# A change to a kernel

A Trainium2 kernel in Tile for eight cores. Each change is traced through the code before it is run; then its result is given, and at the end why.

## The inputs

From the reference program:

~~~python
kernel_name = 'mk_macaron_d1_jaxref_r4_055775'
_drawn_inputs = setup_float32
def setup_float32(seed: int=0):
    np.random.seed(seed)
    _w = jnp.asarray
    def _L0_attn_setup():
        import jax, jax.numpy as jnp
        import numpy as np
        D_MODEL = 256
        D_STATE = 16
        D_CONV = 4
        EXPAND = 2
        D_INNER = D_MODEL * EXPAND
        B_SZ = 2
        SEQ = 1024
        key = jax.random.key(0)
        ks = jax.random.split(key, 11)
        rn = lambda i, shape, scale=1.0: jax.random.normal(ks[i], shape, jnp.float32) * scale
        return {'x': rn(0, (B_SZ, SEQ, D_MODEL)), 'W_in': rn(1, (D_MODEL, D_INNER), D_MODEL ** (-0.5)), 'b_in': rn(2, (D_INNER,), 0.01), 'conv_w': rn(3, (D_INNER, 1, D_CONV), 0.1), 'conv_b': rn(4, (D_INNER,), 0.01), 'A': rn(5, (D_STATE, D_STATE), 0.1), 'Bp': rn(6, (D_STATE,)), 'Cp': rn(7, (D_STATE,)), 'Dp': rn(8, (1,)), 'W_out': rn(9, (D_INNER, D_MODEL), D_INNER ** (-0.5)), 'b_out': rn(10, (D_MODEL,), 0.01)}
    _L0_attn_in = _L0_attn_setup()
    def _L0_ffn_setup():
        import jax, jax.numpy as jnp
        import numpy as np
        B, S, H, F, E = (1, 512, 256, 512, 8)
        def _swiglu(x, wg, wu, wd):
            return jax.nn.silu(x @ wg.T) * (x @ wu.T) @ wd.T
        key = jax.random.key(0)
        ks = jax.random.split(key, 8)
        sc = 1.0 / np.sqrt(H)
        scf = 1.0 / np.sqrt(F)
        return {'hidden_states': jax.random.normal(ks[0], (B, S, H), jnp.float32), 'gate_w': jax.random.normal(ks[1], (E, H), jnp.float32) * sc, 'shared_gate': jax.random.normal(ks[2], (F, H), jnp.float32) * sc, 'shared_up': jax.random.normal(ks[3], (F, H), jnp.float32) * sc, 'shared_down': jax.random.normal(ks[4], (H, F), jnp.float32) * scf, 'r_gate': jax.random.normal(ks[5], (E, F, H), jnp.float32) * sc, 'r_up': jax.random.normal(ks[6], (E, F, H), jnp.float32) * sc, 'r_down': jax.random.normal(ks[7], (E, H, F), jnp.float32) * scf}
    _L0_ffn_in = _L0_ffn_setup()
    _d = {'L0_attn_x': _L0_attn_in['x'], 'L0_attn_W_in': _L0_attn_in['W_in'], 'L0_attn_b_in': _L0_attn_in['b_in'], 'L0_attn_conv_w': _L0_attn_in['conv_w'], 'L0_attn_conv_b': _L0_attn_in['conv_b'], 'L0_attn_A': _L0_attn_in['A'], 'L0_attn_Bp': _L0_attn_in['Bp'], 'L0_attn_Cp': _L0_attn_in['Cp'], 'L0_attn_Dp': _L0_attn_in['Dp'], 'L0_attn_W_out': _L0_attn_in['W_out'], 'L0_attn_b_out': _L0_attn_in['b_out'], 'L0_ffn_gate_w': _L0_ffn_in['gate_w'], 'L0_ffn_shared_gate': _L0_ffn_in['shared_gate'], 'L0_ffn_shared_up': _L0_ffn_in['shared_up'], 'L0_ffn_shared_down': _L0_ffn_in['shared_down'], 'L0_ffn_r_gate': _L0_ffn_in['r_gate'], 'L0_ffn_r_up': _L0_ffn_in['r_up'], 'L0_ffn_r_down': _L0_ffn_in['r_down']}
    _x0 = _d['L0_attn_x']
    _d['L0_attn_x'] = jax.random.normal(jax.random.fold_in(jax.random.key(0), 1), (2, 2048, 256), dtype=_x0.dtype)
    del _x0
    return _d
def setup_float32(seed=0):
    import zlib
    import numpy as np
    out = dict(_drawn_inputs(seed))
    spreads = {}
    factors = {'L0_attn_b_in': 5.005, 'L0_attn_b_out': 4.562}
    for name, (base, spread) in spreads.items():
        noise = np.random.default_rng([zlib.crc32(name.encode()), seed]).standard_normal(out[name].shape)
        drawn = base * np.exp(spread * noise) if base else spread * noise
        out[name] = jnp.asarray(drawn.astype(out[name].dtype))
    for name, factor in factors.items():
        out[name] = (out[name] * factor).astype(out[name].dtype)
    return out
def setup_inputs():
    return {k: jnp.asarray(v).astype(jnp.bfloat16) for k, v in setup_float32(0).items()}
~~~

## The kernel

This version passes the check below.

~~~python
import numpy as np
from concourse import bass, mybir
from concourse.alu_op_type import AluOpType as ALU
from concourse.libnrt import PhysicalAddress, get_dma_mask_from_physical, logical_to_physical_core_id
F32 = mybir.dt.float32
BF = mybir.dt.bfloat16
F16 = mybir.dt.float16
BF_NP = mybir.dt.np(BF)
ACTF = mybir.ActivationFunctionType
AX = mybir.AxisListType
ALLCORES = ("core_a", "core_b", "hbm")
CAP = 32
def input_shard_spec():
    return {
        "L0_attn_x": ("core_a", ("core_b", "hbm"), None),
        "L0_ffn_r_gate": (ALLCORES, None, None),
        "L0_ffn_r_up": (ALLCORES, None, None),
        "L0_ffn_r_down": (ALLCORES, None, None),
    }
def _tables():
    sel = np.zeros((8, 16, 384), np.float32)
    sel1 = np.zeros((8, 128, 8), np.float32)
    for me in range(8):
        q = me % 4
        for d in (1, 2, 3):
            if q - d >= 0:
                for i in range(16):
                    sel[me, i, (d - 1) * 128 + (me - d) * 16 + i] = 1.0
            sel1[me, :, 3 + d] = 1.0 if q >= d else 0.0
        if q >= 1:
            for j in range(3):
                sel1[me, (me - 1) * 16 + j, j] = 1.0
    cf = np.zeros((128, 64), np.float32)
    p = np.arange(128)
    cf[:, 0] = 128 * (p // 16) + p % 16
    cf[:, 1] = cf[:, 0] + 16
    cf[:, 8:16] = 8 - np.arange(8)
    cf[:, 16:20] = -0.5
    cf[0:16, 32:48] = np.eye(16)
    cb = np.zeros((128, 416), np.float32)
    cb[:, 0:128] = np.eye(128)
    cb[:, 128:256] = np.triu(np.ones((128, 128)), 1)
    cb[:, 256:384] = 1.0
    cb[:, 384:416] = np.tile(128.0 * np.arange(8), 4)[None, :]
    cb = cb.astype(BF_NP)
    ch = np.zeros((128, 384), np.float16)
    ch[:, 0:256] = 128 * (np.arange(256) // 32) + np.arange(256) % 32
    ch[:, 256:384] = np.eye(128)
    u16 = lambda a: np.ascontiguousarray(a).view(np.uint16)
    t1 = np.concatenate([u16(cb[:, 0:128]), u16(cf)], axis=1)
    t2 = np.concatenate([u16(cb[:, 128:416]), u16(ch)], axis=1)
    return sel, sel1, t1, t2
def kernel(tc, ins, outs):
    nc = tc.nc
    x = ins["L0_attn_x"]
    out = outs[0]
    groups = [list(range(8))]
    sel_np, sel1_np, t1_np, t2_np = _tables()
    sel_d = nc.inline_tensor(sel_np, "sel_tab")
    sel1_d = nc.inline_tensor(sel1_np, "sel1_tab")
    t1_d = nc.inline_tensor(t1_np, "tab1")
    t2_d = nc.inline_tensor(t2_np, "tab2")
    idf_d = nc.inline_tensor(np.eye(128, dtype=np.float32), "idf_tab")
    scr = nc.dram_tensor("kscr", [128 * 640], BF)
    with (
        tc.sbuf_pool(name="per", bufs=1) as per,
        tc.sbuf_pool(name="wk", bufs=2) as wk,
        tc.psum_pool(name="ps", bufs=6) as psp,
        tc.psum_pool(name="pset", bufs=2) as pset,
    ):
        def psum(shape, dt=F32):
            return psp.tile(shape, dt, tag="ps", name="ps")
        def psum_s(shape, dt=F32):
            return pset.tile(shape, dt, tag="pset", name="pset")
        pid = nc.sync.partition_id()
        gw = per.tile([8, 256], BF, name="gw")
        nc.scalar.dma_start(gw[:], ins["L0_ffn_gate_w"][:, :])
        x0b = per.tile([128, 4, 256], BF, name="x0b")
        nc.sync.dma_start(x0b[:], x[0].rearrange("(i p) d -> p i d", p=128))
        tab1 = per.tile([128, 256], mybir.dt.uint16, name="tab1")
        nc.scalar.dma_start(tab1[:], t1_d[:, :])
        A0 = per.tile([16, 16], BF, name="A0")
        nc.sync.dma_start(A0[:], ins["L0_attn_A"][:, :])
        bc = per.tile([16, 2], BF, name="bc")
        nc.scalar.dma_start(bc[:, 0:1], ins["L0_attn_Bp"][:].unsqueeze(1))
        nc.sync.dma_start(bc[:, 1:2], ins["L0_attn_Cp"][:].unsqueeze(1))
        allo = per.tile([128, 2, 8, 512], BF, name="allo")
        nc.vector.memset(allo[:, 0], 0.0)
        nc.gpsimd.memset(allo[:, 1], 0.0)
        nat = {}
        def load_nat(nm, src, p_tiles, free, eng):
            t = per.tile([128, p_tiles, free], BF, name=nm)
            eng.dma_start(t[:], src.rearrange("(t p) f -> p t f", p=128))
            nat[nm] = t
        nc.scalar.preload_act_table_set("silu_and_others")
        load_nat("sg", ins["L0_ffn_shared_gate"][:], 4, 256, nc.scalar)
        load_nat("su", ins["L0_ffn_shared_up"][:], 4, 256, nc.sync)
        tab2 = per.tile([128, 672], mybir.dt.uint16, name="tab2")
        nc.scalar.dma_start(tab2[:], t2_d[:, :])
        load_nat("ng", ins["L0_ffn_r_gate"][0], 4, 256, nc.scalar)
        load_nat("nu", ins["L0_ffn_r_up"][0], 4, 256, nc.sync)
        load_nat("nd", ins["L0_ffn_r_down"][0], 2, 512, nc.scalar)
        load_nat("sd", ins["L0_ffn_shared_down"][:], 2, 512, nc.sync)
        load_nat("win", ins["L0_attn_W_in"][:], 2, 512, nc.sync)
        load_nat("wout", ins["L0_attn_W_out"][:], 4, 256, nc.sync)
        dp = per.tile([1, 512], BF, name="dp")
        nc.gpsimd.memset(dp[:, 1:512], 0.0)
        nc.sync.dma_start(dp[:, 0:1], ins["L0_attn_Dp"][:].unsqueeze(0))
        selt = per.tile([16, 384], F32, name="selt")
        nc.sync.dma_start(selt[:], sel_d[bass.ds(pid, 1)].rearrange("a i f -> (a i) f"))
        sel1t = per.tile([128, 8], F32, name="sel1t")
        nc.sync.dma_start(sel1t[:], sel1_d[bass.ds(pid, 1)].rearrange("a i f -> (a i) f"))
        idf = per.tile([128, 128], F32, name="idf")
        nc.sync.dma_start(idf[:], idf_d[:, :])
        cw = per.tile([128, 4, 4], BF, name="cw")
        nc.sync.dma_start(cw[:], ins["L0_attn_conv_w"][:].rearrange("(t p) o j -> p t (o j)", p=128))
        rows = per.tile([1, 256], BF, name="rows")
        nc.sync.dma_start(rows[:], ins["L0_attn_b_out"][:].unsqueeze(0))
        bor = rows[:]
        boc = per.tile([128, 2], BF, name="boc")
        cb = per.tile([128, 2, 4], BF, name="cb")
        with nc.allow_non_contiguous_dma(reason="small"):
            nc.sync.dma_start(cb[:, 0, :], ins["L0_attn_conv_b"][:].rearrange("(t p) -> p t", p=128))
            nc.sync.dma_start(cb[:, 1, :], ins["L0_attn_b_in"][:].rearrange("(t p) -> p t", p=128))
            nc.sync.dma_start(boc[:], ins["L0_attn_b_out"][:].rearrange("(t p) -> p t", p=128))
        ident = tab1[:, 0:128].bitcast(BF)
        cf = tab1[:, 128:256].bitcast(F32)
        cbt = tab2[:, 0:288].bitcast(BF)
        ch16 = tab2[:, 288:672].bitcast(F16)
        tri = cbt[:, 0:128]
        ones_b = cbt[:, 128:256]
        e128 = cbt[0:1, 256:288]
        iota = ch16[:, 0:256]
        ident16 = ch16[:, 256:384]
        tg = cf[:, 0:2]
        w8 = cf[:, 8:16]
        id16f = cf[0:16, 32:48]
        gsum = per.tile([8, 1], F32, name="gsum")
        nc.vector.reduce_sum(gsum[:], gw[:], AX.X)
        nc.vector.tensor_scalar(gsum[:], gsum[:], 1.0 / 256, None, ALU.mult)
        gwc = per.tile([8, 256], F32, name="gwc")
        nc.vector.tensor_scalar(gwc[:], gw[:], gsum[:], None, ALU.subtract)
        xr0 = per.tile([128, 2, 512], BF, name="xr0")
        for h in range(2):
            ps = psum([128, 2, 256], BF)
            for j in range(2):
                for k in range(2):
                    nc.tensor.transpose(ps[:, k, j * 128:(j + 1) * 128], x0b[:, 2 * h + j, k * 128:(k + 1) * 128], ident)
            (nc.vector.tensor_copy if h else nc.scalar.copy)(xr0[:, :, h * 256:(h + 1) * 256], ps[:])
        gps = psum([128, 2, 8])
        for k in range(2):
            nc.tensor.matmul(gps[:, k, :], gwc[:, k * 128:(k + 1) * 128], id16f[0:8, 0:8], start=True, stop=True)
        gwf = per.tile([128, 2, 8], F32, name="gwf")
        nc.vector.tensor_copy(gwf[:], gps[:])
        gwh = per.tile([128, 2, 16], BF, name="gwh")
        nc.vector.tensor_copy(gwh[:, :, 0:8], gwf[:])
        nc.vector.tensor_sub(gwh[:, :, 8:16], gwf[:], gwh[:, :, 0:8])
        def transpose_w(dst, src, src_tiles, free, eng):
            n = free // 128
            ps = psum([128, n, src_tiles * 128], BF)
            for t in range(src_tiles):
                for k in range(n):
                    nc.tensor.transpose(ps[:, k, t * 128:(t + 1) * 128], src[:, t, k * 128:(k + 1) * 128], ident)
            if eng is nc.scalar:
                nc.scalar.copy(dst, ps[:])
            else:
                nc.vector.tensor_copy(dst, ps[:])
        WG = per.tile([128, 2, 512], BF, name="WG")
        WU = per.tile([128, 2, 512], BF, name="WU")
        WD = per.tile([128, 4, 256], BF, name="WD")
        SG = per.tile([128, 2, 512], BF, name="SG")
        SU = per.tile([128, 2, 512], BF, name="SU")
        SD = per.tile([128, 4, 256], BF, name="SD")
        def stats(src, tiles):
            n = len(tiles)
            st = wk.tile([128, n, 6], F32, name="st%d" % n)
            mv = wk.tile([128, n, 2], F32, name="mv%d" % n)
            for j, i in enumerate(tiles):
                nc.vector.bn_stats(st[:, j, :], src(i))
                nc.vector.bn_aggr(mv[:, j, :], st[:, j, :])
            ve = wk.tile([128, n], F32, name="ve%d" % n)
            nc.vector.tensor_scalar(ve[:], mv[:, :, 1], 1e-5, None, ALU.add)
            rstd = wk.tile([128, n], F32, name="rstd%d" % n)
            nc.gpsimd.tensor_tensor(rstd[:], ve[:], cf[:, 16:16 + n], ALU.pow)
            return mv, rstd
        class Ffn:
            pass
        def ffn_state(tag):
            f = Ffn()
            f.tag = tag
            f.xh = wk.tile([128, 4, 256], BF, name="xh")
            f.xT = wk.tile([128, 2, 512], BF, name="xT")
            f.PT = wk.tile([128, 2, 4, 128], BF, name="PT", bufs=1)
            f.xr = []
            return f
        def normalise(f, src, tiles, mv, rstd, pool=False):
            n = len(tiles)
            nmr = wk.tile([128, n], F32, name="nmr%d" % n)
            nc.vector.scalar_tensor_tensor(nmr[:], mv[:, :, 0], -1.0, rstd[:], ALU.mult, ALU.mult)
            for j, i in enumerate(tiles):
                if i % 2 and pool:
                    nc.gpsimd.tensor_scalar(f.xh[:, i, :], src(i), rstd[:, j:j + 1], nmr[:, j:j + 1], ALU.mult, ALU.add)
                elif i % 2:
                    nc.scalar.activation(f.xh[:, i, :], src(i), ACTF.Identity, bias=nmr[:, j:j + 1], scale=rstd[:, j:j + 1])
                else:
                    nc.vector.tensor_scalar(f.xh[:, i, :], src(i), rstd[:, j:j + 1], nmr[:, j:j + 1], ALU.mult, ALU.add)
        def transposed(f, tiles):
            for h in range(tiles[0] // 2, tiles[-1] // 2 + 1):
                ps = psum([128, 2, 256], BF)
                for j in range(2):
                    for k in range(2):
                        nc.tensor.transpose(ps[:, k, j * 128:(j + 1) * 128], f.xh[:, 2 * h + j, k * 128:(k + 1) * 128], ident)
                nc.scalar.copy(f.xT[:, :, h * 256:(h + 1) * 256], ps[:])
        def route(tiles, lg, rstd):
            n = len(tiles)
            T_ = lambda nm, shape, dt=F32: wk.tile([128, *shape], dt, name="%s%d" % (nm, n))
            lgs = T_("lgs", [n, 8])
            nc.vector.reduce_sum(lgs[:], lg[:].rearrange("p n (two e) -> p n e two", two=2), AX.X)
            mx = T_("mx", [n])
            nc.vector.reduce_max(mx[:], lgs[:], AX.X)
            eq = T_("eq", [n, 8])
            nc.vector.tensor_tensor(eq[:], lgs[:], mx[:].unsqueeze(2).to_broadcast([128, n, 8]), ALU.is_equal)
            nc.vector.tensor_mul(eq[:], eq[:], w8.unsqueeze(1).to_broadcast([128, n, 8]))
            m2 = T_("m2", [n])
            nc.vector.reduce_max(m2[:], eq[:], AX.X)
            oh = T_("oh", [n, 8], BF)
            nc.vector.tensor_tensor(oh[:], eq[:], m2[:].unsqueeze(2).to_broadcast([128, n, 8]), ALU.is_equal)
            rk = psum([128, n * 8])
            nc.tensor.matmul(rk[:], ones_b[0:1, :], e128[:, 0:n * 8], start=True, stop=False)
            nc.tensor.matmul(rk[:], tri, oh[:].rearrange("p i e -> p (i e)"), start=False, stop=True)
            mr = T_("mr", [n])
            nc.vector.tensor_mul(mr[:], mx[:], rstd[:])
            sc = T_("sc", [n])
            nc.scalar.activation(sc[:], mr[:], ACTF.Tanh, scale=0.5)
            nc.vector.tensor_scalar(sc[:], sc[:], 0.5, 0.5, ALU.mult, ALU.add)
            t1 = T_("t1", [n, 8])
            nc.vector.tensor_mul(t1[:], rk[:].rearrange("p (i e) -> p i e", e=8), oh[:])
            pos = T_("pos", [n])
            nc.vector.reduce_sum(pos[:], t1[:], AX.X)
            return pos, sc
        def dispatch(f, tiles, pos, sc):
            for j0 in range(0, len(tiles), 2):
                h = tiles[j0] // 2
                P = wk.tile([128, 2, 256], BF, name="P")
                for j in range(2):
                    nc.vector.tensor_scalar(P[:, j, :], iota, pos[:, j0 + j:j0 + j + 1], sc[:, j0 + j:j0 + j + 1], ALU.is_equal, ALU.mult)
                xs = wk.tile([128, 8, 2, 2, 32], BF, name="xs")
                for k in range(2):
                    dps = psum([128, 2, 256])
                    for j in range(2):
                        nc.tensor.matmul(dps[:, j, :], f.xh[:, 2 * h + j, k * 128:(k + 1) * 128], P[:, j, :], start=True, stop=True)
                    o = xs[:, :, k]
                    s = dps[:].rearrange("p j (e s) -> p e j s", e=8)
                    if k:
                        nc.vector.tensor_copy(o, s)
                    else:
                        nc.scalar.copy(o, s)
                r = wk.tile([128, 8, 128], BF, name="xr")
                f.xr.append(r)
                with tc.collective(replica_groups=groups, shared_outs=[r[:]], sems=1, stream="x%d" % h) as cc:
                    inc = cc.remote_dma_broadcast_einops(r[:], xs[:].rearrange("p e k j s -> p e (k j s)"), remote_sem=cc.sems[0],
                                                         rearrange="R p S f -> S p R f")
                    cc.wait_inc(cc.sems[0], inc, acquire=[r[:]])
        def onehots(f, tiles, pos):
            n = len(tiles)
            posb = wk.tile([128, n, 128], F16, name="posb%d" % n)
            nc.scalar.copy(posb[:], pos[:].unsqueeze(2).to_broadcast([128, n, 128]))
            pb = psum([128, n, 128])
            for j in range(n):
                nc.tensor.matmul(pb[:, j, :], posb[:, j, :], ident16, start=True, stop=True)
            for sh in range(2):
                nc.vector.tensor_scalar(f.PT[:, sh, tiles[0]:tiles[-1] + 1, :], pb[:], tg[:, sh:sh + 1], None, ALU.is_equal)
        def ffn_body(f, emit, mid=None):
            hs = wk.tile([128, 4, 512], BF, name="hs", bufs=1)
            hE = [wk.tile([128, 4, 512], BF, name="hE%d" % h, bufs=1) for h in range(2)]
            def gated(G, U_, rhs, dst, fi):
                fs = slice(fi * 128, (fi + 1) * 128)
                g = psum([128, 512])
                u = psum([128, 512])
                for W, o in ((G, g), (U_, u)):
                    for k in range(2):
                        nc.tensor.matmul(o[:], W[:, k, fs], rhs(k), start=k == 0, stop=k == 1)
                sg = wk.tile([128, 512], BF, name="sg")
                nc.scalar.activation(sg[:], g[:], ACTF.Silu)
                nc.vector.tensor_mul(dst, sg[:], u[:])
            def xview(h):
                v = f.xr[h][:].rearrange("p c (k t s) -> p k t c s", k=2, t=4)
                return lambda k: v[:, k]
            for fi in range(4):
                gated(SG, SU, lambda k: f.xT[:, k, :], hs[:, fi, :], fi)
            if mid is not None:
                mid()
            yr = []
            def down(h):
                ys = wk.tile([128, 4, 256], BF, name="ys")
                for tp in range(2):
                    y = psum([128, 2, 256])
                    for tt in range(2):
                        t = tp * 2 + tt
                        for fi in range(4):
                            nc.tensor.matmul(y[:, tt, :], hE[h][:, fi, t * 128:(t + 1) * 128], WD[:, fi, :], start=fi == 0, stop=fi == 3)
                    nc.scalar.copy(ys[:, tp * 2:tp * 2 + 2, :], y[:])
                r = wk.tile([128, 4, 256], BF, name="yr")
                yr.append(r)
                with tc.collective(replica_groups=groups, shared_outs=[r[:]], sems=1, stream="y%d" % h) as cc:
                    inc = cc.remote_dma_broadcast_einops(r[:], ys[:], remote_sem=cc.sems[0], rearrange="R (S p) t f -> S (R p) t f")
                    cc.wait_inc(cc.sems[0], inc, acquire=[r[:]])
            accs = {}
            def shared_down(h):
                a = psum([128, 2, 256])
                accs[h] = a
                for j in range(2):
                    i = 2 * h + j
                    for fi in range(4):
                        nc.tensor.matmul(a[:, j, :], hs[:, fi, i * 128:(i + 1) * 128], SD[:, fi, :],
                                         start=fi == 0 and j == 0, stop=False, skip_group_check=True)
            def combine(h):
                for j in range(2):
                    i = 2 * h + j
                    for sh in range(2):
                        nc.tensor.matmul(accs[h][:, j, :], f.PT[:, sh, i, :], yr[h][:, j * 2 + sh, :],
                                         start=False, stop=sh == 1, skip_group_check=True)
                emit(h, accs[h])
            for fi in range(4):
                gated(WG, WU, xview(0), hE[0][:, fi, :], fi)
            gated(WG, WU, xview(1), hE[1][:, 0, :], 0)
            down(0)
            for fi in range(1, 4):
                gated(WG, WU, xview(1), hE[1][:, fi, :], fi)
            shared_down(0)
            combine(0)
            down(1)
            shared_down(1)
            combine(1)
        RQ = per.tile([16, 520], F32, name="RQ")
        RL, Q = RQ[:, 0:128], RQ[:, 128:256]
        RLb = per.tile([16, 516], BF, name="RLb")
        RLl = per.tile([16, 512], BF, name="RLl")
        pw = {}
        pw[1] = per.tile([16, 32], F32, name="PP1")
        nc.scalar.activation(pw[1][:, 0:16], A0[:], ACTF.Tanh)
        tps = psum_s([16, 16])
        nc.tensor.matmul(tps[:], pw[1][:, 0:16], id16f, start=True, stop=True)
        nc.vector.tensor_copy(pw[1][:, 16:32], tps[:])
        nc.vector.tensor_copy(RL[:, 0:1], bc[:, 1:2])
        nc.vector.tensor_copy(Q[:, 127:128], bc[:, 0:1])
        def power(a, b):
            np_ = psum_s([16, 32])
            nc.tensor.matmul(np_[:, 0:16], pw[a][:, 16:32], pw[b][:, 0:16], start=True, stop=True)
            nc.tensor.matmul(np_[:, 16:32], pw[b][:, 0:16], pw[a][:, 16:32], start=True, stop=True)
            pw[a + b] = per.tile([16, 32], F32, name="PP%d" % (a + b))
            nc.vector.tensor_copy(pw[a + b][:], np_[:])
        def doubling(m):
            power(m, m)
            r = psum_s([16, 2, 64])
            nc.tensor.matmul(r[:, 0, 0:m], pw[m][:, 0:16], RL[:, 0:m], start=True, stop=True)
            nc.tensor.matmul(r[:, 1, 0:m], pw[m][:, 16:32], Q[:, 128 - m:128], start=True, stop=True)
            gap = 256 - 3 * m
            nc.vector.tensor_copy(RQ[:, m:m + 2 * gap].rearrange("p (two x) -> p two x", two=2)[:, :, 0:m] if True
                                  else bass.AP(RQ.tensor, RQ[:, m:m + 1].offset, [[512, 16], [gap, 2], [1, m]]), r[:, :, 0:m])
        f1 = ffn_state("a")
        all4 = [0, 1, 2, 3]
        src0 = lambda i: x0b[:, i, :]
        mv, rstd = stats(src0, all4)
        lg = psum([128, 4, 16])
        for i in range(4):
            for k in range(2):
                nc.tensor.matmul(lg[:, i, :], xr0[:, k, i * 128:(i + 1) * 128], gwh[:, k, :], start=k == 0, stop=k == 1)
        pos, sc = route(all4, lg, rstd)
        transpose_w(SG[:], nat["sg"], 4, 256, nc.scalar)
        transpose_w(SU[:], nat["su"], 4, 256, nc.scalar)
        normalise(f1, src0, all4, mv, rstd, True)
        transposed(f1, all4)
        transpose_w(WG[:], nat["ng"], 4, 256, nc.scalar)
        dispatch(f1, all4, pos, sc)
        for m in (1, 2, 4, 8, 16, 32, 64):
            doubling(m)
        power(128, 128)
        power(256, 128)
        power(256, 256)
        power(512, 512)
        transpose_w(WU[:], nat["nu"], 4, 256, nc.scalar)
        transpose_w(WD[:], nat["nd"], 2, 512, nc.vector)
        transpose_w(SD[:], nat["sd"], 2, 512, nc.scalar)
        rl = psum_s([16, 512])
        nc.tensor.matmul(rl[:, 0:128], id16f, RL, start=True, stop=True)
        for m in (128, 256, 384):
            nc.tensor.matmul(rl[:, m:m + 128], pw[m][:, 0:16], RL, start=True, stop=True)
        nc.scalar.copy(RLb[:, 0:512], rl[:])
        nc.vector.tensor_sub(RLl[:], rl[:], RLb[:, 0:512])
        r = psum_s([16, 8])
        nc.tensor.matmul(r[:, 0:1], pw[512][:, 0:16], RL[:, 0:1], start=True, stop=True)
        nc.vector.tensor_copy(RLb[:, 512:513], r[:, 0:1])
        bpb = per.tile([16, 128], BF, name="bpb")
        nc.vector.tensor_copy(bpb[:], bc[:, 0:1].to_broadcast([16, 128]))
        kps = psum_s([128, 512])
        nc.tensor.matmul(kps[:], bpb[:], RLb[:, 0:512], start=True, stop=False)
        nc.tensor.matmul(kps[:], ones_b[0:1, :], dp[:], start=False, stop=False)
        nc.tensor.matmul(kps[:], bpb[:], RLl[:], start=False, stop=True)
        kb = per.tile([128, 640], BF, name="kb")
        nc.gpsimd.memset(kb[:, 0:128], 0.0)
        nc.scalar.copy(kb[:, 128:640], kps[:])
        nc.sync.dma_start(scr[:].rearrange("(p f) -> p f", p=128), kb[:])
        T = per.tile([128, 512], BF, name="T")
        skew = bass.AP(scr, 128, [[639, 128], [1, 512]])
        nc.sync.dma_start(T[:], skew)
        PW = per.tile([128, 4, 48], BF, name="PW")
        nc.vector.memset(PW[:], 0.0)
        qT = psum_s([128, 4, 16])
        for c in range(4):
            rhs = pw[128 * (3 - c)][:, 16:32] if c < 3 else id16f
            nc.tensor.matmul(qT[:, c, :], Q, rhs, start=True, stop=True)
            nc.vector.tensor_copy(PW[:, c, 32:35], T[:, 509 - 128 * c:512 - 128 * c])
        nc.vector.tensor_copy(PW[:, :, 0:16], qT[:])
        hs3 = per.tile([16, 4], F32, name="hs3")
        r = psum_s([16, 8])
        for c in range(4):
            nc.tensor.matmul(r[:, 0:1], PW[:, c, 0:16], ones_b[:, 0:1], start=c == 0, stop=c == 3)
        nc.vector.tensor_copy(hs3[:, 0:1], r[:, 0:1])
        for d in range(2):
            r = psum_s([16, 8])
            nc.tensor.matmul(r[:, 0:1], pw[512][:, 16:32], hs3[:, d:d + 1], start=True, stop=True)
            nc.vector.tensor_copy(hs3[:, d + 1:d + 2], r[:, 0:1])
        hm = per.tile([16, 2, 3], F32, name="hm")
        nc.vector.memset(hm[:], 0.0)
        nc.vector.tensor_mul(hm[:, 0, :], hs3[:, 0:3], sel1t[0:16, 4:7])
        nc.vector.tensor_mul(hm[:, 1, 0:2], hs3[:, 0:2], sel1t[0:16, 5:7])
        hq = per.tile([16, 2], F32, name="hq")
        nc.vector.reduce_sum(hq[:], hm[:], AX.X)
        hqb = per.tile([16, 2, 128], BF, name="hqb")
        nc.vector.tensor_copy(hqb[:], hq[:].unsqueeze(2).to_broadcast([16, 2, 128]))
        Sb = per.tile([128, 515], BF, name="Sb")
        sps = psum_s([128, 512])
        for c in range(4):
            nc.tensor.matmul(sps[:, c * 128:512], ones_b, T[:, 0:512 - c * 128], start=c == 0, stop=False, skip_group_check=True)
        nc.tensor.matmul(sps[:], hqb[:, 0, :], RLb[:, 1:513], start=False, stop=True, skip_group_check=True)
        nc.scalar.copy(Sb[:, 3:515], sps[:])
        sp2 = psum_s([128, 4])
        for c in range(4):
            nc.tensor.matmul(sp2[:, 0:3], ones_b, T[:, 509 - c * 128:512 - c * 128], start=c == 0, stop=False)
        nc.tensor.matmul(sp2[:, 0:3], hqb[:, 1, :], RLb[:, 510:513], start=False, stop=True)
        nc.vector.tensor_scalar(Sb[:, 0:3], sp2[:, 0:3], sel1t[:, 4:5], None, ALU.mult)
        M0 = per.tile([128, 515], BF, name="M0")
        w0p = psum_s([16, 2, 128])
        for d in range(3):
            lhs = (id16f, pw[512][:, 16:32], pw[1024][:, 16:32])[d]
            nc.tensor.matmul(w0p[:, 0, :], lhs, selt[:, d * 128:(d + 1) * 128], start=d == 0, stop=d == 2)
        for d in range(2):
            lhs = (id16f, pw[512][:, 16:32])[d]
            nc.tensor.matmul(w0p[:, 1, :], lhs, selt[:, (d + 1) * 128:(d + 2) * 128], start=d == 0, stop=d == 1)
        W0 = per.tile([16, 2, 128], BF, name="W0")
        nc.vector.tensor_copy(W0[:], w0p[:])
        M0 = per.tile([128, 515], BF, name="M0")
        mps = psum_s([128, 512])
        nc.tensor.matmul(mps[:], W0[:, 0, :], RLb[:, 1:513], start=True, stop=True)
        nc.scalar.copy(M0[:, 3:515], mps[:])
        mp2 = psum_s([128, 4])
        nc.tensor.matmul(mp2[:, 0:3], W0[:, 1, :], RLb[:, 510:513], start=True, stop=True)
        nc.vector.tensor_copy(M0[:, 0:3], mp2[:, 0:3])
        sel1b = per.tile([128, 4], BF, name="sel1b")
        nc.vector.tensor_copy(sel1b[:, 0:3], sel1t[:, 0:3])
        bo128 = per.tile([128, 256], BF, name="bo128")
        nc.gpsimd.memset(bo128[:], 0.0)
        nc.gpsimd.tensor_copy(bo128[0:1, :], bor)
        WoG = per.tile([128, 4, 16], BF, name="WoG")
        bog = per.tile([128, 16], BF, name="bog")
        nc.gpsimd.memset(bog[:], 0.0)
        def router_out():
            wops = psum([128, 2, 512], BF)
            for t in range(4):
                for k in range(2):
                    nc.tensor.transpose(wops[:, k, t * 128:(t + 1) * 128], nat["wout"][:, t, k * 128:(k + 1) * 128], ident)
            WoT = per.tile([128, 2, 512], BF, name="WoT")
            nc.scalar.copy(WoT[:], wops[:])
            wg_ps = psum_s([128, 4, 16])
            for t in range(4):
                for k in range(2):
                    nc.tensor.matmul(wg_ps[:, t, :], WoT[:, k, t * 128:(t + 1) * 128], gwh[:, k, :], start=k == 0, stop=k == 1)
            wgf = per.tile([128, 4, 8], F32, name="wgf")
            nc.vector.reduce_sum(wgf[:], wg_ps[:].rearrange("p n (two e) -> p n e two", two=2), AX.X)
            nc.vector.tensor_copy(WoG[:, :, 0:8], wgf[:])
            nc.vector.tensor_sub(WoG[:, :, 8:16], wgf[:], WoG[:, :, 0:8])
            bog_ps = psum_s([1, 16])
            for k in range(2):
                nc.tensor.matmul(bog_ps[:], boc[:, k:k + 1], gwh[:, k, :], start=k == 0, stop=k == 1)
            bgf = per.tile([1, 8], F32, name="bgf")
            nc.vector.reduce_sum(bgf[:], bog_ps[:].rearrange("p (two e) -> p e two", two=2), AX.X)
            nc.vector.tensor_copy(bog[0:1, 0:8], bgf[:])
            nc.vector.tensor_sub(bog[0:1, 8:16], bgf[:], bog[0:1, 0:8])
        x1 = per.tile([128, 4, 256], F32, name="x1")
        def emit1(h, a):
            for j in range(2):
                nc.vector.scalar_tensor_tensor(x1[:, 2 * h + j, :], a[:, j, :], 0.5, x0b[:, 2 * h + j, :], ALU.mult, ALU.add)
        def mid1():
            onehots(f1, all4, pos)
            router_out()
        ffn_body(f1, emit1, mid1)
        dg = per.tile([128, 4, 6, 128], BF, name="dg")
        cwf = per.tile([128, 4, 6], F32, name="cwf")
        nc.vector.tensor_copy(cwf[:, :, 0:4], cw[:])
        nc.vector.tensor_copy(cwf[:, :, 4:6], cb[:].rearrange("p two t -> p t two"))
        for t in range(4):
            for j in (5, 0, 1, 2, 3, 4):
                nc.gpsimd.tensor_scalar(dg[:, t, j, :], ident, cwf[:, t, j:j + 1], None, ALU.mult)
        xc = wk.tile([128, 4, 256], BF, name="xh")
        xl = per.tile([128, 4, 256], BF, name="xl")
        xT = wk.tile([128, 2, 512], BF, name="xT")
        xlT = per.tile([128, 2, 512], BF, name="xlT")
        U = per.tile([128, 4, 512], BF, name="U")
        mean1 = per.tile([128, 4], F32, name="mean1")
        for h in range(2):
            mv, rstd = stats(lambda i: x1[:, i, :], [2 * h, 2 * h + 1])
            nc.vector.tensor_copy(mean1[:, 2 * h:2 * h + 2], mv[:, :, 0])
            ps = psum([128, 2, 256], BF)
            for j in range(2):
                i = 2 * h + j
                nc.vector.tensor_scalar(xc[:, i, :], x1[:, i, :], mv[:, j, 0:1], None, ALU.subtract)
                for k in range(2):
                    nc.tensor.transpose(ps[:, k, j * 128:(j + 1) * 128], xc[:, i, k * 128:(k + 1) * 128], ident)
            nc.scalar.copy(xT[:, :, h * 256:(h + 1) * 256], ps[:])
            for j in range(2):
                i = 2 * h + j
                ups = psum([128, 512])
                for k in range(2):
                    nc.tensor.matmul(ups[:], xT[:, k, i * 128:(i + 1) * 128], nat["win"][:, k, :], start=k == 0, stop=k == 1)
                if j:
                    nc.vector.tensor_scalar(U[:, i, :], ups[:], rstd[:, j:j + 1], None, ALU.mult)
                else:
                    nc.scalar.activation(U[:, i, :], ups[:], ACTF.Copy, scale=rstd[:, j:j + 1])
        pps = psum_s([48, 512])
        for c in range(4):
            nc.tensor.matmul(pps[:], PW[:, c, :], U[:, c, :], start=c == 0, stop=c == 3)
        pay = per.tile([16, 2, 512], BF, name="pay")
        nc.vector.tensor_copy(pay[:, 0, :], pps[0:16, :])
        nc.scalar.copy(pay[:, 1, :], pps[32:48, :])
        E = per.tile([128, 2, 512], BF, name="E")
        with tc.collective(replica_groups=groups, shared_outs=[E[:]], sems=1, stream="st") as cc:
            (recv,) = cc.sems
            inc = cc.remote_dma_broadcast_einops(E[:], pay[:], remote_sem=recv, repeat="R p a f -> S (R p) a f")
            cc.wait_inc(recv, inc, acquire=[E[:]])
        zp = {}
        for hh in range(2):
            for tp in range(2):
                z = psum([128, 2, 256])
                zp[hh, tp] = z
                for tt in range(2):
                    t = 2 * tp + tt
                    for c in range(2 * hh + 2):
                        lo = max(0, c * 128 - hh * 256)
                        d0 = hh * 256 + lo - c * 128
                        nc.tensor.matmul(z[:, tt, lo:256], U[:, c, t * 128:(t + 1) * 128], T[:, d0:d0 + 256 - lo],
                                         start=c == 0 and tt == 0, stop=False, skip_group_check=True)
                    nc.tensor.matmul(z[:, tt, :], dg[:, t, 5, :], Sb[:, 3 + hh * 256:259 + hh * 256],
                                     start=False, stop=False, skip_group_check=True)
        for i in range(4):
            nc.vector.scalar_tensor_tensor(xl[:, i, :], x1[:, i, :], mean1[:, i:i + 1], xc[:, i, :], ALU.subtract, ALU.subtract)
        for h in range(2):
            ps = psum([128, 2, 256], BF)
            for j in range(2):
                for k in range(2):
                    nc.tensor.transpose(ps[:, k, j * 128:(j + 1) * 128], xl[:, 2 * h + j, k * 128:(k + 1) * 128], ident)
            nc.scalar.copy(xlT[:, :, h * 256:(h + 1) * 256], ps[:])
        zsb = per.tile([128, 4, 515], BF, name="zsb")
        yT = per.tile([128, 4, 512], BF, name="yT")
        zh = psum_s([128, 4, 4])
        for t in range(4):
            ts_ = slice(t * 128, (t + 1) * 128)
            nc.tensor.matmul(zh[:, t, 0:3], dg[:, t, 5, :], Sb[:, 0:3], start=True, stop=False)
            nc.tensor.matmul(zh[:, t, 0:3], E[:, 0, ts_], M0[:, 0:3], start=False, stop=False)
            nc.tensor.matmul(zh[:, t, 0:3], E[:, 1, ts_], sel1b[:, 0:3], start=False, stop=True)
        nc.vector.tensor_copy(zsb[:, :, 0:3], zh[:, :, 0:3])
        for hh in range(2):
            hc = slice(3 + hh * 256, 259 + hh * 256)
            for t in range(4):
                nc.tensor.matmul(zp[hh, t // 2][:, t % 2, :], E[:, 0, t * 128:(t + 1) * 128], M0[:, hc], start=False, stop=True, skip_group_check=True)
            for tp in range(2):
                (nc.scalar.copy if tp else nc.vector.tensor_copy)(zsb[:, 2 * tp:2 * tp + 2, hc], zp[hh, tp][:])
        x2 = per.tile([128, 4, 256], F32, name="x2")
        f2 = ffn_state("b")
        lgs2, ops2 = [], []
        for hh in range(2):
            lg = psum_s([128, 2, 16])
            lgs2.append(lg)
            for j in range(2):
                sl = slice((2 * hh + j) * 128, (2 * hh + j + 1) * 128)
                for k in range(2):
                    nc.tensor.matmul(lg[:, j, :], xT[:, k, sl], gwh[:, k, :], start=j == 0 and k == 0, stop=False, skip_group_check=True)
                for k in range(2):
                    nc.tensor.matmul(lg[:, j, 0:8], xlT[:, k, sl], gwh[:, k, 0:8], start=False, stop=False, skip_group_check=True)
                nc.tensor.matmul(lg[:, j, :], ones_b, bog[:], start=False, stop=False, skip_group_check=True)
        def conv(hh):
            for tp in range(2):
                yp = psum([128, 2, 256])
                for tt in range(2):
                    t = 2 * tp + tt
                    for j in range(4):
                        nc.tensor.matmul(yp[:, tt, :], dg[:, t, j, :], zsb[:, t, hh * 256 + j:hh * 256 + j + 256], start=j == 0, stop=False)
                    nc.tensor.matmul(yp[:, tt, :], dg[:, t, 4, :], Sb[:, 3 + hh * 256:259 + hh * 256], start=False, stop=True)
                nc.scalar.activation(yT[:, 2 * tp:2 * tp + 2, hh * 256:(hh + 1) * 256], yp[:], ACTF.Silu)
        def project(hh):
            lg = lgs2[hh]
            for j in range(2):
                i = 2 * hh + j
                for t in range(4):
                    nc.tensor.matmul(lg[:, j, :], yT[:, t, i * 128:(i + 1) * 128], WoG[:, t, :], start=False, stop=t == 3, skip_group_check=True)
            op = psum([128, 2, 256])
            ops2.append(op)
            for j in range(2):
                i = 2 * hh + j
                nc.tensor.matmul(op[:, j, :], ident, xc[:, i, :], start=True, stop=False)
                nc.tensor.matmul(op[:, j, :], ident, xl[:, i, :], start=False, stop=False)
                nc.tensor.matmul(op[:, j, :], ones_b, bo128[:], start=False, stop=False)
                for t in range(4):
                    nc.tensor.matmul(op[:, j, :], yT[:, t, i * 128:(i + 1) * 128], nat["wout"][:, t, :], start=False, stop=t == 3)
        def front2(hh):
            tiles = [2 * hh, 2 * hh + 1]
            src2 = lambda i: ops2[hh][:, i % 2, :]
            mv, rstd = stats(src2, tiles)
            pos, sc = route(tiles, lgs2[hh], rstd)
            normalise(f2, src2, tiles, mv, rstd)
            for i in tiles:
                nc.scalar.activation(x2[:, i, :], src2(i), ACTF.Identity, bias=mean1[:, i:i + 1])
            dispatch(f2, tiles, pos, sc)
            transposed(f2, tiles)
            return tiles, pos
        conv(0)
        project(0)
        conv(1)
        fr0 = front2(0)
        project(1)
        fr1 = front2(1)
        def mid2():
            onehots(f2, *fr0)
            onehots(f2, *fr1)
        fin = per.tile([128, 4, 256], BF, name="fin")
        def emit2(h, a):
            hs_ = slice(2 * h, 2 * h + 2)
            nc.vector.scalar_tensor_tensor(fin[:, hs_, :], a[:], 0.5, x2[:, hs_, :], ALU.mult, ALU.add)
        def emit_out(h):
            with tc.collective(replica_groups=groups, shared_outs=[allo[:, h]], sems=1, stream="out%d" % h) as cc:
                for arm in tc.SwitchCoreId([mybir.EngineType.Pool]):
                    rank = arm.logical % 8
                    phys = [logical_to_physical_core_id(arm.logical - rank + r, arm.node_id_4, trn_type="TRN2") for r in range(8)]
                    to = PhysicalAddress.from_phys(phys[0], node_id=arm.node_id_4)
                    masks = [get_dma_mask_from_physical(p, phys[0]) for p in phys]
                    cc.remote_dma(allo[:, h, rank, :], fin[:, 2 * h:2 * h + 2, :].rearrange("p i d -> p (i d)"), remote_sem=cc.sems[0],
                                  pid=to.pnc, routing_id=to.rid, dma_engine_mask=masks[rank])
                    if rank == 0:
                        cc.wait_inc(cc.sems[0], sum(bin(m).count("1") for m in masks), acquire=[allo[:, h]])
            ov_ = out[:].rearrange("b s d -> (b s) d").rearrange("(r i p) d -> p r i d", r=8, p=128)
            for j in range(2):
                nc.sync.dma_start(ov_[:, :, 2 * h + j, :], allo[:, h, :, j * 256:(j + 1) * 256])
        def emit2h(h, a):
            emit2(h, a)
            emit_out(h)
        ffn_body(f2, emit2h, mid2)
~~~

## The check

Each version is built for the chip and then run in the instruction-level simulator with its race detector on. The run must end, and the outputs must be finite and agree with the reference within bounds. A version can fail by a data race, a semaphore race, a deadlock, NaN or inf, wrong values, a read of memory that it has not written, or a refusal by the build. The simulator fills memory that was never written with NaN and refuses most reads of bytes that still belong to an earlier tile. Tile gives a tile its slot at its first write; tiles of one tag take their slots in the order in which the code first writes them, while other ready work may be reordered; a deadlock over slots is found when the kernel is built. The race detector takes semaphore waits and drains, with what follows from them, as order. Queue order serves between TensorE's matmuls and transposes, except in the row-tile case below; on another engine it does not order a compute instruction's write after an earlier compute instruction's read, whatever the distance. It also counts as data races, when nothing orders them, two engines on one PSUM bank and 32-partition quadrant, reads included; two matmuls from different row tiles of one tiling mode into one bank and quadrant; and two Pool instructions in which different Q7 cores both read or both write the same 16 partitions, the cores being counted from each operand's start partition. A wait on an engine's compute instruction covers its earlier compute instructions. Most reads of SBUF or PSUM bytes last written under another tensor's name are refused, padding included.

## Change 1, to the kernel above

~~~diff
--- before.py
+++ after.py
@@ -85,8 +85,6 @@
         nc.scalar.dma_start(bc[:, 0:1], ins["L0_attn_Bp"][:].unsqueeze(1))
         nc.sync.dma_start(bc[:, 1:2], ins["L0_attn_Cp"][:].unsqueeze(1))
         allo = per.tile([128, 2, 8, 512], BF, name="allo")
-        nc.vector.memset(allo[:, 0], 0.0)
-        nc.gpsimd.memset(allo[:, 1], 0.0)
         nat = {}
         def load_nat(nm, src, p_tiles, free, eng):
             t = per.tile([128, p_tiles, free], BF, name=nm)
~~~

### Trace

1. Single hunk: two lines go, `nc.vector.memset(allo[:, 0], 0.0)` and `nc.gpsimd.memset(allo[:, 1], 0.0)`. The buffer is `allo`, `[128, 2, 8, 512]` BF in pool `per` (bufs=1), 2*8*512*2 = 16384 bytes per partition. The tile() call stays. No PSUM bank, tag, shape, index or explicit semaphore changes.

2. Who else writes `allo`? The name occurs in `emit_out(h)` only: `shared_outs=[allo[:, h]]`, `cc.remote_dma(allo[:, h, rank, :], fin[...])`, `acquire=[allo[:, h]]`, and the store `nc.sync.dma_start(ov_[:, :, 2 * h + j, :], allo[:, h, :, j * 256:(j + 1) * 256])`. The remote DMA is thus the only remaining writer.

3. Slot question: does `allo` still get a slot without a memset? Its first write becomes the collective. `E` is likewise declared with tile() and first written as a collective's `shared_outs`; the `xr` and `yr` tiles too. `allo` is the sole holder of its name in a bufs=1 pool, so nothing waits for its slot and no slot cycle forms. The removed memsets carried no explicit wait; they ordered only themselves before the collective.

4. Engine neighbours: on the vector queue the next instruction is `reduce_sum(gsum, gw)`; on gpsimd it is `memset(dp[:, 1:512])`. Neither reads or writes `allo`, so no order that they need disappears.

5. Where does the remote DMA land? `to = PhysicalAddress.from_phys(phys[0], ...)`, with `pid=to.pnc, routing_id=to.rid`. `phys[0]` is the core of rank 0 of the group, independent of the sending arm. Rank 0 sends to core 0 slot `allo[:, h, 0, :]`; rank 4 to core 0 slot `allo[:, h, 4, :]`; rank 7 to core 0 slot `allo[:, h, 7, :]`. Eight slots of 512 elements fill `allo[:, h]` on core 0: 8*512 = 4096 elements per partition, complete for h=0 and for h=1.

6. Core 0 read: `if rank == 0: cc.wait_inc(cc.sems[0], sum(...masks), acquire=[allo[:, h]])` precedes the stores. All eight slots are written and awaited there, so the memset contributed nothing to core 0's values. Core 0 is closed by that wait.

7. Cores 1 to 7: does any line write their own `allo`? The destination core is always `phys[0]`, so no remote DMA lands on ranks 1..7. `fin` is copied out of those cores, never into their `allo`. Each core has its own SBUF, so rank 0's bytes do not appear there.

8. Is the store restricted to rank 0? The loop `for j in range(2): nc.sync.dma_start(ov_..., allo[...])` is indented under the `with`/after the collective, outside `tc.SwitchCoreId` and outside `if rank == 0`. It is therefore executed by all eight cores. For h=0, j=0 core 3 reads `allo[:, 0, :, 0:256]`; for h=1, j=1 it reads `allo[:, 1, :, 256:512]`. Over the four stores the whole 16384 bytes per partition are read.

9. What stood in those bytes before? The two memsets covered exactly `allo[:, 0]` and `allo[:, 1]`, the whole tile, so ranks 1..7 stored zeros into their own `out`. Now nothing on ranks 1..7 writes them before the read. The simulator's fill there is NaN, and a read of memory the version has not written is a named failure.

10. Could the compile-time tracker refuse instead? The collective names `allo[:, h]` as a shared output, in the one traced program common to all cores, so a writer exists in program text. The fault is then seen at run time on the seven cores.

11. Weighing: the unwritten read is certain on cores 1 to 7 on every schedule, at the h=0 store. NaN in those cores' `out` would be its consequence, met later. No race, slot cycle or space growth was found. The remaining doubt is whether the stores of ranks 1..7 are judged at all, since zeros there were tolerated. The forecast is a refusal for reading never-written SBUF.

Verdict before the run: it reads memory that it has not written, or goes out of bounds (chance of passing: 9 in 100).

### Result

The version read memory that it had not written, or went out of bounds.

~~~text
concourse.bass_interp.WorkerFailure: Worker process crashed during simulation: 2 (exit code 1), 3 (exit code 1), 4 (exit code 1), 6 (exit code 1), 7 (exit code 1), 8 (exit code 1)
Worker 2 raised RuntimeError: Attempt to read data for sbuf tensor allo_119 (id: 11) accessed memory that's uninitialized
(The other workers' errors are in this exception's `raised`, and on stderr.)
~~~

## Trying a fix

Steps 7 to 9 found it: worker 2's message names uninitialized `allo_119` (id: 11), the tile that ranks 1 to 7 store unwritten. Workers 2, 3, 4, 6, 7 and 8 crashed; worker 5 likely ended before its own read. A repair must fill every core's `allo[:, h]`, with no memset.

~~~diff
--- before.py
+++ after.py
@@ -637,13 +637,7 @@
         def emit_out(h):
             with tc.collective(replica_groups=groups, shared_outs=[allo[:, h]], sems=1, stream="out%d" % h) as cc:
-                for arm in tc.SwitchCoreId([mybir.EngineType.Pool]):
-                    rank = arm.logical % 8
-                    phys = [logical_to_physical_core_id(arm.logical - rank + r, arm.node_id_4, trn_type="TRN2") for r in range(8)]
-                    to = PhysicalAddress.from_phys(phys[0], node_id=arm.node_id_4)
-                    masks = [get_dma_mask_from_physical(p, phys[0]) for p in phys]
-                    cc.remote_dma(allo[:, h, rank, :], fin[:, 2 * h:2 * h + 2, :].rearrange("p i d -> p (i d)"), remote_sem=cc.sems[0],
-                                  pid=to.pnc, routing_id=to.rid, dma_engine_mask=masks[rank])
-                    if rank == 0:
-                        cc.wait_inc(cc.sems[0], sum(bin(m).count("1") for m in masks), acquire=[allo[:, h]])
+                inc = cc.remote_dma_broadcast_einops(allo[:, h], fin[:, 2 * h:2 * h + 2, :].rearrange("p i d -> p (i d)"),
+                                                     remote_sem=cc.sems[0], repeat="R p f -> S p R f")
+                cc.wait_inc(cc.sems[0], inc, acquire=[allo[:, h]])
             ov_ = out[:].rearrange("b s d -> (b s) d").rearrange("(r i p) d -> p r i d", r=8, p=128)
             for j in range(2):
~~~

Each sender now pushes its 512 elements per partition into slot R of `allo[:, h]` on all eight cores, and each core's stores wait for the full count of 16. All 4096 elements per partition are then written before any read. No tile or space is added. The main risk is that the `repeat=` form is printed only with R on the partitions, so the build may refuse R in the free dimension; the `rearrange=` form already does this. Chance of passing: 83 in 100.

The patched version passed the check.

The run confirms that all eight cores' reads of `allo` are now written ones; it was not run on a chip. The patch cures the fault without the memsets. It gives up the gather to core 0 alone: each sender now pushes to eight cores, and the other ranks store the full result instead of zeros. "A repair must fill every core's `allo[:, h]`" is false: keeping both stores to rank 0, in `emit_out`, would also remove the unwritten read.

## Why change 1 failed

The deciding rule is the check's own, printed above: a version can fail by a read of memory that it has not written, and this holds for each core's SBUF separately. A `shared_outs` entry names a buffer that peers may write; it puts no bytes into a core to which nobody sends. Before the change the two memsets protected the stores of ranks 1 to 7, by giving them zeros to read.

On a chip (not run) the other ranks would copy leftover SBUF bytes into their own `out`. Rank 0's result would be complete in the kernel above and in the failing version. Whether the other cores' `out` counts is not printed, so the harm is unclear; the code shows no hang or corruption of rank 0.

The trace in hindsight. The forecast was right. Steps 5, 7 and 8 decided it, and they hold, as do the counts of 16384 bytes and 4096 elements. One detail of step 8 is loose: the stores are not indented under the `with` but stand after it, at its own level; that they lie outside the switch and run on all eight cores is true. Step 10's doubt, whether the build would refuse first, is settled: the simulator's workers raised the error. Step 11's doubt, whether the other ranks' stores are judged, is settled only so far that the read itself is refused. The message lists six workers, not seven; likely the remaining one was stopped before it reported. The patched version makes the other ranks' `allo` complete, so its pass does not tell whether their `out` is compared.

To carry over. When an initial memset of a gather buffer is removed, list for each core who else writes it, and check that on every core that runs a read of it, all the bytes read were written before, by a peer or by the core itself.
